# A change to a kernel

A Trainium2 kernel in raw Bass. Each change is traced through the code before it is run; then its result is given, and at the end why.

## The inputs

From the reference program:

~~~python
kernel_name = 'mk_decoder_postln_d2_seqx_r8_3a38f2'
~~~

The reference program's inputs, by name, type and shape:

~~~text
x: float32 [16, 64, 512]
ctx_4096: float32 [16, 64, 512]
mask_1x1xSxS2_ff0: float32 [1, 1, 64, 64]
L0_attn_wq: float32 [4096, 512]
L0_attn_wk: float32 [1024, 512]
L0_attn_wv: float32 [1024, 512]
L0_attn_wo: float32 [512, 4096]
L0_xattn_Wq: float32 [512, 64]
L0_xattn_Wkv: float32 [1024, 64]
L0_xattn_Wout: float32 [64, 512]
L0_xattn_b_out: float32 [64]
L0_xattn_g: float32 [1, 64, 1]
L0_ffn_gate_q: int32 [1792, 512]
L0_ffn_gate_s: float32 [1792, 4]
L0_ffn_up_q: int32 [1792, 512]
L0_ffn_up_s: float32 [1792, 4]
L0_ffn_down_q: int32 [512, 1792]
L0_ffn_down_s: float32 [512, 14]
L1_attn_w_qkv: float32 [512, 6144]
L1_attn_w_o: float32 [4096, 512]
L1_xattn_q_proj_w: float32 [4096, 512]
L1_xattn_k_proj_w: float32 [1024, 512]
L1_xattn_v_proj_w: float32 [1024, 512]
L1_xattn_o_proj_w: float32 [512, 4096]
L1_xattn_q_norm_w: float32 [128]
L1_xattn_k_norm_w: float32 [128]
L1_ffn_W_base: float32 [512, 512]
L1_ffn_b_base: float32 [512]
L1_ffn_W_gate: float32 [8, 512]
L1_ffn_W_thr: float32 [512]
L1_ffn_b_thr: float32 [1]
L1_ffn_A_w: float32 [8, 16, 512]
L1_ffn_B_w: float32 [8, 512, 16]
~~~

## The kernel

This version passes the check below. Parts that the changes do not touch are left out, as marked.

~~~python
from contextlib import ExitStack
import concourse.bass as bass
from concourse import mybir
F32 = mybir.dt.float32
F32R = mybir.dt.float32r
I32 = mybir.dt.int32
ALU = mybir.AluOpType
ACT = mybir.ActivationFunctionType
AX_X = mybir.AxisListType.X
P = 128
B, S, DM = 16, 64, 512
TOK = B * S
NT = TOK // P
KT = DM // P
NKV, G, HD = 8, 4, 128
HALF = TOK // 2
EPS = 1e-5
XH, XD = 8, 64
XW = XH * XD
# ... lines 20 to 25 left out
def wait(eng, sem, n):
    if isinstance(n, int) and n <= 0:
        return
    eng.wait_ge(sem, n)
# ... lines 30 to 36 left out
def schedule(rms, project, attend, last=True):
    split = [("WS", c) for c in range(G)]
    if not project:
        ev = [("WP", 7), ("T", 0)] if rms else [("T", 0), ("WP", 7)]
# ... lines 41 to 44 left out
    ev = [("U", 0), ("WP", 7), ("U", 1)] + split + [("U", 2), ("T", 0), ("U", 3)]
# ... lines 46 to 57 left out
    return ev if attend else [e for e in ev if e[0] not in ("WS", "T", "PV", "WO", "WP")]
# ... lines 59 to 70 left out
def program(nc, a):
    with ExitStack() as ctx:
# ... lines 73 to 76 left out
        X = keep("X", [P, NT * DM])
# ... lines 78 to 81 left out
        ident = keep("ident", [P, P])
# ... lines 83 to 89 left out
        pb = [ctx.enter_context(nc.psum_tensor(f"pb{i}", [P, 512], F32)) for i in range(8)]
        xT, cT = (xTh, xTl), (cTh, cTl)
        with ExitStack() as sa:
            def sb(name, shape, dt=F32):
                return sa.enter_context(nc.sbuf_tensor(name, shape, dt))
# ... lines 95 to 107 left out
            oth = sb("oth", [P, 2, G * P], F32R)
            otl = sb("otl", [P, 2, G * P], F32R)
            vst = sb("vst", [P, NT, HD])
            sc_sb = sb("sc_sb", [P, NT, G, S])
            probs = sb("probs", [P, NT, G, P])
            smax = sb("smax", [P, NT, G])
            ssum = sb("ssum", [P, NT, G])
            rs = sb("rs", [P, NT, G])
            rs2 = sb("rs2", [P, NT, G, 2])
            bias = sb("bias", [P, G, S])
# ... lines 118 to 121 left out
            qms = sb("qms", [P, NT, G])
            rq = sb("rq", [P, NT, G])
            norm_w = sb("norm_w", [P, 2])
            kfac = sb("kfac", [P, 1])
        with ExitStack() as sx:
            def sb(name, shape, dt=F32):
                return sx.enter_context(nc.sbuf_tensor(name, shape, dt))
            x_wraw = sb("x_wraw", [P, 2, XW])
            x_wh = sb("x_wh", [P, 2, XW], F32R)
            x_wl = sb("x_wl", [P, 2, XW], F32R)
            x_xh = sb("x_xh", [P, DM], F32R)
            x_xl = sb("x_xl", [P, DM], F32R)
            x_craw = sb("x_craw", [P, DM])
            x_ch = sb("x_ch", [P, DM], F32R)
            x_cl = sb("x_cl", [P, DM], F32R)
            x_wv = sb("x_wv", [P, 4, S])
            x_wo = sb("x_wo", [P, 4, S])
            x_woc = sb("x_woc", [P, 4, S])
            x_wos = sb("x_wos", [P, 4])
            x_u = sb("x_u", [64, XH * S])
            x_bg = sb("x_bg", [P, 2])
# ... lines 143 to 155 stand in the diff
            x_qmx = sb("x_qmx", [P, 4, XH])
            x_qs = sb("x_qs", [P, 4, XH])
            x_qr = sb("x_qr", [P, 4, XH])
            x_gt = sb("x_gt", [64, 2, 512])
# ... lines 160 to 168 left out
            def sb(name, shape, dt=F32):
                return sf.enter_context(nc.sbuf_tensor(name, shape, dt))
# ... lines 171 to 181 left out
            def sb(name, shape, dt=F32):
                return sg.enter_context(nc.sbuf_tensor(name, shape, dt))
# ... lines 184 to 203 left out
        def f32(ap):
            return ap.bitcast(F32)
        def mm3(out, w, x, start, stop):
            (w_hi, w_lo), (x_hi, x_lo) = w, x
            nc.tensor.matmul(out, w_hi, x_hi, start=start, stop=False)
            nc.tensor.matmul(out, w_hi, x_lo, start=False, stop=False)
            return nc.tensor.matmul(out, w_lo, x_hi, start=False, stop=stop)
        def xtile(t):
            return X[:, t * DM:(t + 1) * DM] if isinstance(t, int) else X[:, bass.ds(t * DM, DM)]
# ... lines 213 to 227 left out
        xt_ready = sem("xt_ready")
# ... lines 229 to 250 left out
        A = {n: sem(n) for n in names}
        for n in ("q_sq", "k_ss", "k_ms", "k_rs", "k_nrm", "kt_done", "kt_ready", "kv_free", "q_free", "ss_done", "ss_out",
                  "q_rs", "s_msk", "kf_ready"):
            A[n] = sem(n)
        ld_w = [sem(f"ld_w{c}") for c in range(6)]
# ... lines 256 to 263 stand in the diff
        gs = {n: sem("g_" + n) for n in (
            "in0", "in1", "in2", "in3", "hi", "w", "p1", "ev", "ch", "exp", "z", "zt", "zhi", "zr", "p2", "res", "xb",
            "out0", "out1", "out2", "out3")}
        def stage_end(name):
            return {"attn0": (A["x_added"], 64), "xattn0": (xs["xcp"], 8), "ffn0": (fs["add"], NF * NT),
                    "attn1": (A["x_added"], 128), "xattn1": (A["x_added"], 192)}[name]
        def dve_norm_stats(dve, name, t, src):
# ... lines 271 to 275 left out
            nc.vector.tensor_scalar(var_eps[:, t:t + 1], mv[:, t, 1:2], EPS, None, ALU.add).then_inc(ln_stat, 1)
# ... lines 277 to 281 left out
        def dve_normalise(dve, name, t, src, dst):
            dve.wait_ge(ln_rstd, 8 * LN_NORMS[name] + t + 1)
            nc.vector.tensor_scalar(dst, src, mv[:, t, 0:1], rstd[:, t:t + 1],
                                    ALU.subtract, ALU.mult).then_inc(ln_done, 1)
        def pe_transpose_tile(pe, name, t, bank, free):
            n = 8 * XT_NORMS[name]
            pe.wait_ge(ln_done, 8 * LN_NORMS[name] + t + 1)
            wait(pe, *free) if t < 2 else pe.wait_ge(xt_ready, n + t - 1)
            for k in range(KT):
                last = nc.tensor.transpose(bank[:, k * P:(k + 1) * P], X[:, t * DM + k * P:t * DM + (k + 1) * P],
                                           ident[:, :])
            last.then_inc(xt_done, 1)
        def act_transpose_tile(act, name, t, bank):
            n = 8 * XT_NORMS[name]
            act.wait_ge(xt_done, n + t + 1)
            nc.scalar.activation(xTh[:, :, t * P:(t + 1) * P], bank[:, :].rearrange("p (k n) -> p k n", k=KT),
                                 ACT.Copy).then_inc(xt_hi, 1)
        def dve_transpose_tile(dve, name, t, bank):
            n = 8 * XT_NORMS[name]
            dve.wait_ge(xt_hi, n + t + 1)
            nc.vector.tensor_tensor(xTl[:, :, t * P:(t + 1) * P], bank[:, :].rearrange("p (k n) -> p k n", k=KT),
                                    f32(xTh[:, :, t * P:(t + 1) * P]), ALU.subtract).then_inc(xt_ready, 1)
# ... lines 304 to 338 left out
        def input_quarter(n):
            half, k = n // 2, 2 * (n % 2)
            cols = slice(half * HALF, (half + 1) * HALF)
# ... lines 342 to 346 left out
        def sp_attention(sp, st):
# ... lines 348 to 355 left out
            def load_bias(i):
                if st.per_head_bias:
# ... lines 358 to 360 left out
                    sp.dma_start(bias[:, :, :].rearrange("p g s -> p (g s)"), src).then_inc(ld_b, 16)
            if st.before:
                sp.wait_ge(*stage_end(st.before))
            if st.name == "attn0":
# ... lines 365 to 370 left out
                sp.dma_start(ident[:, :], a["ident"]).then_inc(const_in, 16)
                sp.dma_start(own_half[:, :], a["own_half"]).then_inc(const_in, 16)
            if not st.per_head_bias:
                sp.dma_start(bias[:, 0, :], st.bias_in).then_inc(ld_b, 16)
# ... lines 375 to 405 left out
        def pe_attention(pe, st):
            def unit(i, u):
# ... lines 408 to 413 left out
                bank = pb[u % 2]
                w = lambda k: (wh[:, c, k, :], wl[:, c, k, :])
                if kind != "kv":
                    cols = slice(n * HALF, (n + 1) * HALF)
# ... lines 418 to 429 left out
            def scores(i, j):
# ... lines 431 to 436 left out
                bank = pb[2 + j % 2]
# ... lines 438 to 529 left out
        def act_attention(act, st):
            def unit(i, u):
                kind, g, n = st.units[u]
                if kind == "kv":
                    for m in range(2):
# ... lines 535 to 537 left out
                        nc.scalar.activation(junk[:, :], kst[:, 2 * n + m, :], ACT.Square,
                                             accum_out=kss[:, 2 * n + m:2 * n + m + 1]).then_inc(A["k_ss"], 1)
# ... lines 540 to 545 left out
                cols = slice(n * HALF, (n + 1) * HALF)
# ... lines 547 to 554 left out
            def k_scale(i, n):
                st.need(act, "kt_done", 2 * i + n + 1)
                st.need(act, "kf_ready", 1)
                nc.scalar.activation(k_sb[:, n * HALF:(n + 1) * HALF], pb[7][:, :], ACT.Copy,
                                     scale=kfac[:, 0:1]).then_inc(A["kt_ready"], 1)
# ... lines 560 to 603 left out
        def dve_attention(dve, st):
            def unit(i, u):
                kind, g, n = st.units[u]
                bank = pb[u % 2]
# ... lines 608 to 633 left out
            def scores(i, j):
                g, n = j // 2, j % 2
                bank = pb[2 + j % 2][:, :].rearrange("p (t s) -> p t s", t=4)
# ... lines 637 to 646 left out
                for h in range(2):
                    p0, p1 = 64 * h, 64 * h + 64
                    if st.rms:
                        last = nc.vector.tensor_tensor(
                            dst[p0:p1], bank[p0:p1, :, p0:p1],
                            hn(rq, g, n)[p0:p1].rearrange("p (t o) -> p t o", o=1).to_broadcast([64, 4, S]), ALU.mult)
                    else:
                        last = nc.vector.scalar_tensor_tensor(
# ... lines 655 to 677 left out
            def run(i, events):
                for kind, n in events:
# ... lines 680 to 705 left out
                    elif kind == "WS":
                        st.need(dve, "wo_hi", 4 * (i - 1) + n + 1)
                        nc.vector.tensor_tensor(wol[:, n, :], raw[:, n, :], f32(woh[:, n, :]),
                                                ALU.subtract).then_inc(A["wo_ready"], 1)
            def order(project, attend, last=True):
                ev = schedule(st.rms, project, attend, last)
# ... lines 712 to 721 left out
            if st.rms:
                dve.wait_ge(const_in, 16 * 3)
                nc.vector.scalar_tensor_tensor(kfac[:, :], norm_w[:, 0:1], HD ** -0.5, norm_w[:, 1:2],
                                               ALU.mult, ALU.mult).then_inc(A["kf_ready"], 1)
# ... lines 726 to 747 left out
        def pool_attention(pool, st):
            def split_chunk(i, c):
# ... lines 750 to 755 left out
                nc.gpsimd.tensor_scalar(hi, src, 1.0, 0.0, ALU.mult, ALU.add).then_inc(A["w_hi"], 1)
                st.need(pool, "w_hi", 6 * i + c + 1)
                nc.gpsimd.tensor_tensor(lo, src, f32(hi), ALU.subtract).then_inc(A["w_ready"], 1)
            def split_v(i, n):
# ... lines 760 to 763 left out
                nc.gpsimd.tensor_scalar(hi, src, 1.0, 0.0, ALU.mult, ALU.add).then_inc(A["v_hi"], 1)
                st.need(pool, "v_hi", 2 * i + n + 1)
                nc.gpsimd.tensor_tensor(lo, src, f32(hi), ALU.subtract).then_inc(A["v_ready"], 1)
            def normalise(i, t):
                st.need(pool, "s_rec", 8 * i + (7 if t < 4 else 8))
                st.need(pool, "t_done", 8 * (i - 1) + t + 1)
                nc.gpsimd.tensor_tensor(
# ... lines 771 to 773 left out
                    ALU.mult).then_inc(A["p_ready"], 1)
# ... lines 775 to 823 left out
                pool_split_ffn1(pool, 1)
            for t in range(NT):
                pool_norm_root(pool, st.name, t)
                if st.name == "attn0" and t == 3:
# ... lines 828 to 834 stand in the diff
        def sp_xattn(sp):
            sp.wait_ge(A["proj_done"], 96)
            sp.dma_start(x_wraw[:, :, :], a["x_wqk"]).then_inc(xs["w0"], 16)
            sp.dma_start(x_wv[:, :, :], a["x_wv"]).then_inc(xs["w1"], 16)
            sp.dma_start(x_wo[:, :, :], a["x_wo"]).then_inc(xs["w1"], 16)
            sp.dma_start(x_bg[:, :], a["x_bg"]).then_inc(xs["w2"], 16)
            sp.dma_start(x_blk[:, :], a["x_blk"]).then_inc(xs["w2"], 16)
            def load(p):
                wait(sp, xs["csp"], p)
                src = a["ctx"][p] if isinstance(p, int) else a["ctx"][bass.ds(p, 1)].rearrange("o p n -> p (o n)")
                sp.dma_start(x_craw[:, :], src).then_inc(xs["cin"], 16)
                if isinstance(p, int):
                    sp.wait_ge(*stage_end("attn0"))
                for b in range(2):
                    wait(sp, xs["g"], 2 * (p - 1) + b + 1)
                    src = a["ctxT_pair"][p, b] if isinstance(p, int) else \
                        a["ctxT_pair"][bass.ds(p, 1), b].rearrange("o p n -> p (o n)")
                    sp.dma_start(x_ct[:, b, :, :].rearrange("p k n -> p (k n)"), src).then_inc(xs[f"ctin{b}"], 16)
            load(0)
# ... lines 854 to 870 stand in the diff
        def x_end(run, prepare_ffn0=None):
            run(NT - 1, [e for e in x_steps(True, True, True) if e[0] != "SP"])
# ... lines 873 to 879 stand in the diff
            pe.wait_ge(xs["woc"], 1)
            for h in range(XH):
                r0 = 64 * (h % 2)
                last = nc.tensor.matmul(pb[h % 2][0:64, (h // 2) * S:(h // 2 + 1) * S], x_wv[r0:r0 + 64, h // 2, :],
                                        x_woc[r0:r0 + 64, h // 2, :], start=True, stop=True)
            last.then_inc(xs["u"], 1)
            pe.wait_ge(xs["w2"], 32)
            pe.wait_ge(A["s_out"], 64)
            nc.tensor.matmul(pb[2][:, 0:1], x_blk[:, :], x_bg[:, 0:1], start=True, stop=True).then_inc(xs["bm"], 1)
        def pe_xattn(pe):
            pe.wait_ge(xs["wsp"], 1)
# ... lines 891 to 934 stand in the diff
                                                    x_ekT[:, u, n, :], start=n == 0, stop=n == 3)
                        last.then_inc(xs["g"], 1)
                    elif kind == "M":
                        wait(pe, xs["gt"], 2 * q + u + 1)
                        for n in range(4):
                            last = nc.tensor.matmul(XB["gm"][:, n * P:(n + 1) * P], x_gt[0:64, u, n * P:(n + 1) * P],
                                                    x_u[0:64, n * P:(n + 1) * P], start=True, stop=True)
# ... lines 942 to 948 stand in the diff
                                                    start=(u == 0 and n == 0), stop=(u == 1 and n == 3))
# ... lines 950 to 963 stand in the diff
                        last.then_inc(xt_done, 1)
# ... lines 965 to 977 stand in the diff
            for h in range(2):
                last = nc.scalar.activation(
                    x_u[0:64, :].rearrange("p (k c o) -> p k c o", k=4, c=2)[:, :, h, :],
                    pb[h][0:64, 0:4 * S].rearrange("p (k o) -> p k o", k=4), ACT.Copy)
            last.then_inc(xs["u_out"], 1)
            act.wait_ge(xs["cin"], 16)
            nc.scalar.activation(x_ch[:, :], x_craw[:, :], ACT.Copy).then_inc(xs["chi"], 1)
            act.wait_ge(ln_done, 1)
            nc.scalar.activation(x_xh[:, :], xtile(0), ACT.Copy).then_inc(xs["xhi"], 1)
        def act_xattn(act):
            act.wait_ge(xs["bc"], 1)
            def split_high(q):
                wait(act, xs["cin"], 16 * (q + 1))
                wait(act, xs["k"], 8 * q)
                nc.scalar.activation(x_ch[:, :], x_craw[:, :], ACT.Copy).then_inc(xs["chi"], 1)
                wait(act, xs["q"], 8 * q)
# ... lines 994 to 1012 stand in the diff
                        nc.scalar.activation(x_ekT[:, b, :, s * P:(s + 1) * P],
                                             XB["kt"][:, :].rearrange("p (n d) -> p n d", n=4),
                                             ACT.Copy).then_inc(xs["ekt"], 1)
                    elif kind == "QT":
                        wait(act, xs["qt"], 8 * q + u + 1)
                        wait(act, xs["out"], 2 * (q - 1) + b + 1)
                        nc.scalar.activation(x_q[:, b, :, s * P:(s + 1) * P],
                                             XB["qt"][:, :].rearrange("p (h n) -> p h n", h=4),
                                             ACT.Copy).then_inc(xs["qcp"], 1)
                    elif kind == "G":
                        wait(act, xs["g"], 2 * q + u + 1)
                        nc.scalar.activation(x_gt[0:64, u, :], XB["gm"][0:64, :], ACT.Copy).then_inc(xs["gt"], 1)
                    elif kind == "OC":
                        wait(act, xs["out"], 2 * q + 2)
                        wait(act, xs["y"], q)
                        nc.scalar.activation(x_oc[:, :], XB["out"][:, :], ACT.Identity,
                                             bias=x_bc[:, 0:1]).then_inc(xs["oc"], 1)
# ... lines 1030 to 1036 stand in the diff
                        wait(act, xs["sd"], q + 1)
                        wait(act, xs["y"], q)
                        nc.scalar.activation(x_rd[:, :], x_sd[:, :], ACT.Exp, scale=-0.5).then_inc(xs["rd"], 1)
                    elif kind == "XT":
                        wait(act, xt_done, q + 1)
                        t0 = q * P
                        cols = slice(t0, t0 + P) if isinstance(p, int) else bass.ds(t0, P)
                        nc.scalar.activation(xTh[:, :, cols], XB["gm"][:, :].rearrange("p (k n) -> p k n", k=KT),
                                             ACT.Copy).then_inc(xt_hi, 1)
                        wait(act, ln_done, 8 + q + 1)
                        nc.scalar.activation(xtile(q), x_xn[:, :], ACT.Copy).then_inc(xs["xcp"], 1)
# ... lines 1048 to 1055 stand in the diff
                elif after == "VAR":
                    high_weight(act, 0, 2)
            x_end(run, prepare_ffn0)
        def dve_xattn_setup(dve, part):
            if part == 0:
                dve.wait_ge(xs["w1"], 32)
                nc.vector.tensor_reduce(x_wos[:, :], x_wo[:, :, :], AX_X, ALU.add).then_inc(xs["wos"], 1)
                nc.vector.memset(x_eps[:, :], EPS)
                dve.wait_ge(xs["wos"], 1)
                nc.vector.scalar_tensor_tensor(
                    x_woc[:, :, :], x_wos[:, :].rearrange("p (k o) -> p k o", o=1).to_broadcast([P, 4, S]), -1.0 / S,
                    x_wo[:, :, :], ALU.mult, ALU.add).then_inc(xs["woc"], 1)
                return
            dve.wait_ge(xs["bm"], 1)
            nc.vector.tensor_tensor(x_bc[:, :], x_bg[:, 0:1], pb[2][:, 0:1], ALU.subtract).then_inc(xs["bc"], 1)
# ... lines 1071 to 1108 stand in the diff
                        if isinstance(q, int) and q == 0:
                            dve.wait_ge(xs["zero"], 1)
                        wait(dve, xs["m"], 2 * q + u + 1)
                        wait(dve, xs["krz"], 2 * q + u + 1)
                        wait(dve, xs["out"], 2 * (q - 1) + u + 1)
                        bank = XB["gm"][:, :].rearrange("p (h o) -> p h o", h=4)
                        for h in range(2):
                            r = slice(64 * h, 64 * h + 64)
                            last = nc.vector.scalar_tensor_tensor(
                                x_m[r, :, u, 64 * u:64 * u + 64], bank[r, :, 64 * h:64 * h + 64], XD ** -0.5,
                                x_krz[r, 4 * u:4 * u + 4].rearrange("p (h o) -> p h o", o=1).to_broadcast([64, 4, S]),
                                ALU.mult, ALU.mult)
                        last.then_inc(xs["mr"], 1)
                    elif kind == "Y":
                        wait(dve, xs["rd"], q + 1)
                        nc.vector.scalar_tensor_tensor(x_y[:, :], x_oc[:, :], x_bg[:, 1:2], x_rd[:, :], ALU.mult,
                                                       ALU.mult).then_inc(xs["y"], 1)
                        wait(dve, xs["y"], q + 1)
                        nc.vector.tensor_tensor(x_r[:, :], x_y[:, :], xtile(q), ALU.add).then_inc(xs["r"], 1)
# ... lines 1128 to 1133 left out
                        nc.vector.tensor_scalar(var_eps[:, 0:1], mv[:, 0, 1:2], EPS, None,
                                                ALU.add).then_inc(ln_stat, 1)
                    elif kind == "XN":
                        dve.wait_ge(ln_rstd, 8 + q + 1)
                        nc.vector.tensor_scalar(x_xn[:, :], x_r[:, :], mv[:, 0, 0:1], rstd[:, 0:1],
                                                ALU.subtract, ALU.mult).then_inc(ln_done, 1)
                    elif kind == "XT":
                        dve.wait_ge(xt_hi, q + 1)
                        t0 = q * P
                        cols = slice(t0, t0 + P) if isinstance(p, int) else bass.ds(t0, P)
                        nc.vector.tensor_tensor(xTl[:, :, cols], XB["gm"][:, :].rearrange("p (k n) -> p k n", k=KT),
                                                f32(xTh[:, :, cols]), ALU.subtract).then_inc(xt_ready, 1)
# ... lines 1146 to 1153 stand in the diff
                        dequantise(dve, 0, c)
            x_end(run, prepare_ffn0)
        def pool_xattn_setup(pool):
            pool.wait_ge(xs["chi"], 1)
            nc.gpsimd.tensor_tensor(x_wl[:, :, :], x_wraw[:, :, :], f32(x_wh[:, :, :]),
                                    ALU.subtract).then_inc(xs["wsp"], 1)
# ... lines 1160 to 1168 stand in the diff
            def run(p, events):
                for kind, u, age in events:
                    s = u % 4
# ... lines 1172 to 1180 stand in the diff
                    elif kind == "Y":
                        pool.wait_ge(ln_stat, 8 + q + 1)
                        nc.gpsimd.tensor_tensor(rstd[:, 0:1], var_eps[:, 0:1], mhalf[:, 0:1],
# ... lines 1184 to 1193 stand in the diff
            x_end(run, prepare_ffn0)
        def sp_ffn0(sp):
            def load(i):
                for c in range(3):
                    wait(sp, fs["dq"], 3 * (i - 1) + c + 1)
                    q, s = a["f_q"], a["f_s"]
                    if isinstance(i, int):
                        q, s = q[i, c], s[i:i + 1, c].to_broadcast([P, 1024])
                    else:
                        q = q[bass.ds(i, 1), c].rearrange("o p n -> p (o n)")
                        s = s[bass.ds(i, 1), c].to_broadcast([P, 1024])
# ... lines 1205 to 1211 left out
            sp.dma_start(f_c[:, :, :], a["ctxT"][:, 0:2, :]).then_inc(fs["cin"], 16)
            sp.wait_ge(fs["c"], 2)
            sp.dma_start(f_c[:, :, :], a["ctxT"][:, 2:4, :]).then_inc(fs["cin"], 16)
            with sp.Fori(2, NF) as i:
                load(i)
        def f_gate(m, which, k):
            return slice((which * KT + k) * P, (which * KT + k + 1) * P)
        def pe_ffn0(pe, first_half):
            def step(i, units):
                for u in units:
# ... lines 1222 to 1224 left out
                    cols = slice(n * HALF, (n + 1) * HALF)
# ... lines 1226 to 1233 left out
                for t in range(NT):
                    wait(pe, fs["w"], 3 * i + 3)
                    wait(pe, fs["i"], 4 * i + (2 if t < 4 else 4))
                    wait(pe, fs["add"], 8 * i + t - 1)
# ... lines 1238 to 1246 left out
            pe.wait_ge(xt_ready, 8)
# ... lines 1248 to 1252 left out
        def high_weight(act, i, c):
# ... lines 1254 to 1258 left out
            nc.scalar.activation(f_wh[:, c, :], f_w[:, c, :], ACT.Copy).then_inc(fs["whi"], 1)
        def act_ffn0(act):
# ... lines 1261 to 1264 left out
            def high_hidden(i, u):
# ... lines 1266 to 1268 left out
                nc.scalar.activation(f_ih[:, m, n * HALF:(n + 1) * HALF], f_it[:, u % 2, :],
                                     ACT.Copy).then_inc(fs["ihi"], 1)
# ... lines 1271 to 1287 left out
        def dequantise(dve, i, c):
            wait(dve, fs[f"in{c}"], 32 * (i + 1))
            wait(dve, fs["w"], 3 * (i - 1) + c + 1)
            nc.vector.tensor_tensor(f_w[:, c, :], f_q[:, c, :], f_s[:, c, :], ALU.mult).then_inc(fs["dq"], 1)
        def dve_ffn0(dve):
            def hidden(i, u):
                wait(dve, fs["sg"], 4 * i + u + 1)
                wait(dve, fs["i"], 4 * i + u - 1)
                nc.vector.tensor_tensor(f_it[:, u % 2, :], pb[2 + u % 2][:, :], f_sg[:, u % 2, :],
                                        ALU.mult).then_inc(fs["it"], 1)
            def step(i, more, last):
# ... lines 1299 to 1304 left out
                for t in range(NT):
# ... lines 1306 to 1308 left out
                    wait(dve, fs["add"], 8 * (i - 1) + t + 1)
                    nc.vector.tensor_tensor(xtile(t), pb[4 + t % 2][:, :], xtile(t), ALU.add).then_inc(fs["add"], 1)
# ... lines 1311 to 1327 left out
        def pool_ffn0(pool):
            def low_hidden(i, u):
                n, m = u // 2, u % 2
                cols = slice(n * HALF, (n + 1) * HALF)
# ... lines 1332 to 1362 left out
        G_PARTS = [slice(KT * DM, KT * DM + KT * GC), slice(KT * DM + KT * GC, None)] + \
# ... lines 1364 to 1383 left out
        def pool_split_ffn1(pool, n):
            cols = G_PARTS[n]
# ... lines 1386 to 1447 left out
                nc.vector.tensor_copy(g_hid[:, t, :], pb[6 + t % 2][:, 0:GC]).then_inc(gs["ev"], 1)
# ... lines 1449 to 1643 left out
~~~

## The check

Each version is built for the chip and then run in the instruction-level simulator with its race detector on. The run must end, and the outputs must be finite and agree with the reference within bounds. A version can fail by a data race, a semaphore race, a deadlock, NaN or inf, wrong values, a read of memory that it has not written, or a refusal by the build. The simulator fills memory that was never written with NaN and refuses most reads of bytes that still belong to an earlier tile.

## Change 1, to the kernel above

~~~diff
--- before.py
+++ after.py
@@ -143,13 +143,12 @@
             x_bc = sb("x_bc", [P, 1])
             x_blk = sb("x_blk", [P, P])
             x_eps = sb("x_eps", [P, 1])
-            x_ek = sb("x_ek", [P, 2, 512])
+            x_ek = sb("x_ek", [P, 4, 512])
             x_e = sb("x_e", [P, 4, 512])
-            x_en = sb("x_en", [P, 2, 512])
+            x_en = sb("x_en", [P, 4, 512])
             x_ekT = sb("x_ekT", [P, 2, 4, 512])
             x_q = sb("x_q", [P, 2, 4, 512])
             x_ct = sb("x_ct", [P, 2, KT, XD])
-            x_kmx = sb("x_kmx", [P, 8])
             x_knm = sb("x_knm", [P, 8])
             x_kz = sb("x_kz", [P, 8])
             x_krz = sb("x_krz", [P, 8])
@@ -256,8 +255,8 @@
         ld_o = [sem(f"ld_o{c}") for c in range(4)]
         ld_b = sem("ld_b")
         xs = {n: sem("x_" + n) for n in (
-            "w0", "w1", "w2", "wsp", "wos", "woc", "u", "u_out", "bm", "bc", "zero", "cin", "ctin0", "ctin1", "xhi", "xsp", "chi",
-            "csp", "k", "kmax", "kneg", "kexp", "kt", "ekt", "g", "gt", "m", "krz", "mr", "q", "qmax", "qsub", "qexp",
+            "w0", "w1", "w2", "wneg", "wsp", "wos", "woc", "u", "u_out", "bm", "bc", "zero", "cin", "ctin0", "ctin1", "xhi", "xsp", "chi",
+            "csp", "k", "kneg", "kexp", "kt", "ekt", "g", "gt", "m", "krz", "mr", "q", "qmax", "qsub", "qexp",
             "qsum", "qrec", "qn", "qt", "qcp", "out", "oc", "osq", "var", "sd", "rd", "y", "r", "xcp")}
         fs = {n: sem("f_" + n) for n in (
             "in0", "in1", "in2", "dq", "whi", "w", "gu", "sg", "it", "ihi", "i", "dn", "add", "cin", "chi", "c")}
@@ -828,7 +827,7 @@
                     pool_xattn_setup(pool)
                 if st.name == "attn0" and t == 5:
                     context_low(pool, 0)
-                    first_input_low(pool)
+                    input_low(pool, 0)
                 if st.name == "xattn1" and t + 2 < len(G_PARTS):
                     pool_split_ffn1(pool, t + 2)
         XB = dict(k=(pb[0], pb[7]), q=(pb[1], pb[2]), kt=pb[3], qt=pb[4], gm=pb[5], out=pb[6])
@@ -854,17 +853,17 @@
             with sp.Fori(1, NT) as p:
                 load(p)
         def x_steps(new, mid, old):
-            ev = [("QS", 7, 1), ("XL", 0, 0), ("OUT", 0, 1), ("KT", 7, 1), ("K", 0, 0), ("Q", 0, 0), ("QT", 6, 1)]
-            ev += [("K", 1, 0), ("Q", 1, 0), ("QS", 0, 0), ("KT", 0, 0), ("QT", 7, 1), ("Y", 0, 2)]
-            ev += [("K", 2, 0), ("Q", 2, 0), ("QS", 1, 0), ("KT", 1, 0), ("G", 1, 1), ("QT", 0, 0)]
-            ev += [("XN", 0, 2)]
-            ev += [("K", 3, 0), ("Q", 3, 0), ("QS", 2, 0), ("KT", 2, 0), ("QT", 1, 0), ("M", 1, 1)]
-            ev += [("K", 4, 0), ("Q", 4, 0), ("QS", 3, 0), ("OUT", 1, 1), ("XT", 0, 2), ("KT", 3, 0), ("QT", 2, 0)]
-            ev += [("OC", 0, 1), ("K", 5, 0), ("Q", 5, 0), ("QS", 4, 0), ("KT", 4, 0), ("QT", 3, 0), ("G", 0, 0)]
-            ev += [("K", 6, 0), ("Q", 6, 0), ("QS", 5, 0), ("KT", 5, 0), ("QT", 4, 0), ("M", 0, 0)]
-            ev += [("K", 7, 0), ("Q", 7, 0), ("QS", 6, 0), ("SP", 0, -1), ("KT", 6, 0), ("QT", 5, 0), ("VAR", 0, 1)]
+            ev = [("K", 0, 0), ("RT", 0, 2), ("Q", 0, 0), ("QS", 6, 1), ("QS", 7, 1)]
+            ev += [("KT", 6, 1), ("QT", 4, 1), ("KT", 7, 1), ("QT", 5, 1), ("G", 0, 1)]
+            ev += [("K", 1, 0), ("M", 0, 1), ("Q", 1, 0), ("QS", 0, 0), ("QS", 1, 0)]
+            ev += [("KT", 0, 0), ("QT", 6, 1), ("G", 1, 1), ("KT", 1, 0), ("QT", 7, 1), ("Y", 0, 2), ("XN", 0, 2)]
+            ev += [("K", 2, 0), ("M", 1, 1), ("Q", 2, 0), ("QS", 2, 0), ("QS", 3, 0)]
+            ev += [("KT", 2, 0), ("OUT", 0, 1), ("KT", 3, 0), ("XT", 0, 2), ("QT", 0, 0)]
+            ev += [("K", 3, 0), ("SP", 0, -1), ("Q", 3, 0), ("QS", 4, 0), ("QS", 5, 0)]
+            ev += [("KT", 4, 0), ("OUT", 1, 1), ("OC", 0, 1), ("QT", 1, 0), ("KT", 5, 0), ("QT", 2, 0), ("QT", 3, 0),
+                   ("VAR", 0, 1)]
             live = {-1: new, 0: new, 1: mid, 2: old}
-            return [e for e in ev if live[e[2]] and (mid or e[0] != "XL")]
+            return [e for e in ev if live[e[2]]]
         def x_run(run):
             run(0, x_steps(True, False, False))
             run(1, x_steps(True, True, False))
@@ -873,7 +872,7 @@
             for e in x_steps(False, True, True):
                 run(NT, [e])
                 if prepare_ffn0:
-                    prepare_ffn0(e[0])
+                    prepare_ffn0(e[0], e[1])
             run(NT + 1, x_steps(False, False, True))
         def pe_xattn_setup(pe):
             pe.wait_ge(A["proj_free"], 96)
@@ -891,44 +890,50 @@
             pe.wait_ge(xs["u_out"], 1)
             def run(p, events):
                 for kind, u, age in events:
-                    b, s = u // 4, u % 4
-                    r = slice(64 * b, 64 * b + 64)
                     q = p - age
                     if kind == "K":
                         if u == 0:
                             wait(pe, xs["csp"], q + 1)
-                        wait(pe, xs["kexp"], 8 * q + u - 1)
-                        cols = slice(s * P, (s + 1) * P)
-                        mm3(XB["k"][u % 2][:, :], (x_wh[r, 1, cols], x_wl[r, 1, cols]), (x_ch[r, :], x_cl[r, :]), True,
-                            True).then_inc(xs["k"], 1)
+                        wait(pe, xs["kexp"], 8 * q + 2 * u)
+                        cols = slice(u * P, (u + 1) * P)
+                        for w_part, c_part in ((x_wh, x_ch), (x_wh, x_cl), (x_wl, x_ch)):
+                            for b in range(2):
+                                r = slice(64 * b, 64 * b + 64)
+                                last = nc.tensor.matmul(XB["k"][b][:, :], w_part[r, 1, cols], c_part[r, :],
+                                                        start=w_part is x_wh and c_part is x_ch, stop=w_part is x_wl)
+                                if w_part is x_wl:
+                                    last.then_inc(xs["k"], 1)
                     elif kind == "Q":
                         if u == 0:
                             wait(pe, xs["xsp"], q + 1)
-                        wait(pe, xs["qsub"], 8 * q + u - 1)
-                        cols = slice(s * P, (s + 1) * P)
-                        mm3(XB["q"][u % 2][:, :], (x_xh[r, cols], x_xl[r, cols]), (x_wh[r, 0, :], x_wl[r, 0, :]), True,
-                            True).then_inc(xs["q"], 1)
+                        wait(pe, xs["qsub"], 8 * q + 2 * u)
+                        cols = slice(u * P, (u + 1) * P)
+                        for x_part, w_part in ((x_xh, x_wh), (x_xh, x_wl), (x_xl, x_wh)):
+                            for b in range(2):
+                                r = slice(64 * b, 64 * b + 64)
+                                last = nc.tensor.matmul(XB["q"][b][:, :], x_part[r, cols], w_part[r, 0, :],
+                                                        start=x_part is x_xh and w_part is x_wh, stop=x_part is x_xl)
+                                if x_part is x_xl:
+                                    last.then_inc(xs["q"], 1)
                     elif kind == "KT":
                         wait(pe, xs["kexp"], 8 * q + u + 1)
                         wait(pe, xs["ekt"], 8 * q + u)
                         for n in range(4):
                             last = nc.tensor.transpose(XB["kt"][:, n * P:(n + 1) * P],
-                                                       x_ek[:, u % 2, n * P:(n + 1) * P], ident[:, :])
+                                                       x_ek[:, u % 4, n * P:(n + 1) * P], ident[:, :])
                         last.then_inc(xs["kt"], 1)
                     elif kind == "QT":
                         wait(pe, xs["qn"], 8 * q + u + 1)
                         wait(pe, xs["qcp"], 8 * q + u)
                         for n in range(4):
                             last = nc.tensor.transpose(XB["qt"][:, n * P:(n + 1) * P],
-                                                       x_en[:, u % 2, n * P:(n + 1) * P], ident[:, :])
+                                                       x_en[:, u % 4, n * P:(n + 1) * P], ident[:, :])
                         last.then_inc(xs["qt"], 1)
                     elif kind == "G":
-                        wait(pe, xs["ekt"], 8 * q + 4 * u + 4)
+                        wait(pe, xs["ekt"], 8 * q + 7 + u)
                         wait(pe, xs[f"ctin{u}"], 16 * (q + 1))
                         if u == 0:
-                            wait(pe, xt_ready, p - 1)
-                        else:
-                            wait(pe, xs["sd"], p - 1)
+                            wait(pe, xs["sd"], q)
                         wait(pe, xs["mr"], 2 * q + u)
                         for n in range(4):
                             last = nc.tensor.matmul(XB["gm"][0:64, :], x_ct[:, u, n, :],
@@ -942,7 +947,7 @@
                         last.then_inc(xs["m"], 1)
                     elif kind == "OUT":
                         wait(pe, xs["mr"], 2 * q + u + 1)
-                        wait(pe, xs["qcp"], 8 * q + 4 * u + 4)
+                        wait(pe, xs["qcp"], 8 * q + 7 + u)
                         wait(pe, xs["osq"], q)
                         for n in range(4):
                             last = nc.tensor.matmul(XB["out"][:, :], x_m[:, n, u, :], x_q[:, u, n, :],
@@ -950,14 +955,14 @@
                         last.then_inc(xs["out"], 1)
                     elif kind == "VAR":
                         wait(pe, xs["osq"], q + 1)
-                        wait(pe, xt_ready, p - 1)
-                        wait(pe, xs["mr"], 2 * NT if isinstance(p, int) and p == NT else 2 * p + 1)
+                        wait(pe, xt_ready, q)
+                        wait(pe, xs["mr"], 2 * q + 2)
                         nc.tensor.matmul(XB["gm"][:, :], x_blk[:, :], x_sq[:, :], start=True,
                                          stop=True).then_inc(xs["var"], 1)
                     elif kind == "XT":
                         wait(pe, ln_done, 8 + q + 1)
                         wait(pe, xs["sd"], q + 1)
-                        wait(pe, xs["mr"], 2 * NT if isinstance(p, int) and p > NT else 2 * p)
+                        wait(pe, xs["mr"], 2 * NT if isinstance(p, int) and p > NT else 2 * q + 4)
                         for k in range(KT):
                             last = nc.tensor.transpose(XB["gm"][:, k * P:(k + 1) * P], x_xn[:, k * P:(k + 1) * P],
                                                        ident[:, :])
@@ -965,13 +970,15 @@
             x_run(run)
             with pe.Fori(2, NT - 1) as p:
                 run(p, x_steps(True, True, True))
-            def prepare_ffn0(after):
+            def prepare_ffn0(after, u):
                 if after == "VAR":
                     pe_ffn0(pe, True)
             x_end(run, prepare_ffn0)
         def act_xattn_setup(act, part):
             if part == 0:
                 act.wait_ge(xs["w0"], 16)
+                nc.scalar.activation(x_wraw[:, 1, :], x_wraw[:, 1, :], ACT.Copy, scale=-1.0).then_inc(xs["wneg"], 1)
+                act.wait_ge(xs["wneg"], 1)
                 nc.scalar.activation(x_wh[:, :, :], x_wraw[:, :, :], ACT.Copy).then_inc(xs["chi"], 1)
                 return
             act.wait_ge(xs["u"], 1)
@@ -994,19 +1001,23 @@
                 nc.scalar.activation(x_xh[:, :], xtile(q), ACT.Copy).then_inc(xs["xhi"], 1)
             def run(p, events):
                 for kind, u, age in events:
-                    b, s = u // 4, u % 4
+                    b, s = u % 2, u // 2
                     q = p - age
                     if kind == "SP":
                         split_high(q)
                     elif kind == "K":
-                        wait(act, xs["kneg"], 8 * q + u + 1)
-                        wait(act, xs["kt"], 8 * q + u - 1)
-                        wait(act, xs["krz"], 2 * (q - 1) + b + 1)
-                        nc.scalar.activation(x_ek[:, u % 2, :], XB["k"][u % 2][:, :], ACT.Exp, bias=x_knm[:, u:u + 1],
-                                             accum_out=x_kz[:, u:u + 1]).then_inc(xs["kexp"], 1)
+                        for b in range(2):
+                            v = 2 * u + b
+                            wait(act, xs["kneg"], 8 * q + v + 1)
+                            wait(act, xs["kt"], 8 * q + v - 3)
+                            wait(act, xs["krz"], 2 * (q - 1) + b + 1)
+                            nc.scalar.activation(x_ek[:, v % 4, :], XB["k"][b][:, :], ACT.Exp, bias=x_knm[:, v:v + 1],
+                                                 scale=-1.0, accum_out=x_kz[:, 4 * b + u:4 * b + u + 1]
+                                                 ).then_inc(xs["kexp"], 1)
                     elif kind == "Q":
-                        wait(act, xs["qsub"], 8 * q + u + 1)
-                        nc.scalar.activation(x_e[:, s, :], x_e[:, s, :], ACT.Exp).then_inc(xs["qexp"], 1)
+                        for v in (2 * u, 2 * u + 1):
+                            wait(act, xs["qsub"], 8 * q + v + 1)
+                            nc.scalar.activation(x_e[:, v % 4, :], x_e[:, v % 4, :], ACT.Exp).then_inc(xs["qexp"], 1)
                     elif kind == "KT":
                         wait(act, xs["kt"], 8 * q + u + 1)
                         wait(act, xs["g"], 2 * (q - 1) + b + 1)
@@ -1030,7 +1041,7 @@
                         wait(act, xs["var"], q)
                         nc.scalar.activation(x_sq[:, :], XB["out"][:, :], ACT.Square,
                                              bias=x_bc[:, 0:1]).then_inc(xs["osq"], 1)
-                    elif kind == "VAR":
+                    elif kind == "RT":
                         wait(act, xs["var"], q + 1)
                         nc.scalar.activation(x_sd[:, :], XB["gm"][:, :], ACT.Ln,
                                              bias=x_eps[:, 0:1]).then_inc(xs["sd"], 1)
@@ -1048,8 +1059,8 @@
             x_run(run)
             with act.Fori(2, NT - 1) as p:
                 run(p, x_steps(True, True, True))
-            def prepare_ffn0(after):
-                if after == "M":
+            def prepare_ffn0(after, u):
+                if after == "M" and u == 1:
                     act.wait_ge(xs["g"], 2 * NT)
                     high_weight(act, 0, 0)
                     high_weight(act, 0, 1)
@@ -1071,38 +1082,34 @@
         def dve_xattn(dve):
             def run(p, events):
                 for kind, u, age in events:
-                    b, s = u // 4, u % 4
                     q = p - age
-                    if kind == "XL":
-                        wait(dve, xs["xhi"], q + 1)
-                        nc.vector.tensor_tensor(x_xl[:, :], xtile(q), f32(x_xh[:, :]),
-                                                ALU.subtract).then_inc(xs["xsp"], 1)
-                    elif kind == "K":
-                        wait(dve, xs["k"], 8 * q + u + 1)
-                        nc.vector.tensor_reduce(x_kmx[:, u:u + 1], XB["k"][u % 2][:, :], AX_X,
-                                                ALU.max).then_inc(xs["kmax"], 1)
-                        wait(dve, xs["kmax"], 8 * q + u + 1)
-                        wait(dve, xs["kexp"], 8 * (q - 1) + u + 1)
-                        nc.vector.tensor_scalar(x_knm[:, u:u + 1], x_kmx[:, u:u + 1], -1.0, None,
-                                                ALU.mult).then_inc(xs["kneg"], 1)
+                    if kind == "K":
+                        for b in range(2):
+                            v = 2 * u + b
+                            wait(dve, xs["k"], 8 * q + v + 1)
+                            wait(dve, xs["kexp"], 8 * (q - 1) + v + 1)
+                            nc.vector.tensor_reduce(x_knm[:, v:v + 1], XB["k"][b][:, :], AX_X,
+                                                    ALU.min).then_inc(xs["kneg"], 1)
                     elif kind == "Q":
-                        bank = XB["q"][u % 2][:, :].rearrange("p (h d) -> p h d", h=XH)
-                        wait(dve, xs["q"], 8 * q + u + 1)
-                        nc.vector.tensor_reduce(x_qmx[:, s, :], bank, AX_X, ALU.max).then_inc(xs["qmax"], 1)
-                        wait(dve, xs["qmax"], 8 * q + u + 1)
-                        wait(dve, xs["qn"], 8 * q + u - 3)
-                        nc.vector.tensor_tensor(
-                            x_e[:, s, :].rearrange("p (h d) -> p h d", h=XH), bank,
-                            x_qmx[:, s, :].rearrange("p (h o) -> p h o", o=1).to_broadcast([P, XH, XD]),
-                            ALU.subtract).then_inc(xs["qsub"], 1)
+                        for b in range(2):
+                            v = 2 * u + b
+                            bank = XB["q"][b][:, :].rearrange("p (h d) -> p h d", h=XH)
+                            wait(dve, xs["q"], 8 * q + v + 1)
+                            nc.vector.tensor_reduce(x_qmx[:, v % 4, :], bank, AX_X, ALU.max).then_inc(xs["qmax"], 1)
+                            wait(dve, xs["qmax"], 8 * q + v + 1)
+                            wait(dve, xs["qn"], 8 * q + v - 3)
+                            nc.vector.tensor_tensor(
+                                x_e[:, v % 4, :].rearrange("p (h d) -> p h d", h=XH), bank,
+                                x_qmx[:, v % 4, :].rearrange("p (h o) -> p h o", o=1).to_broadcast([P, XH, XD]),
+                                ALU.subtract).then_inc(xs["qsub"], 1)
                     elif kind == "QS":
                         wait(dve, xs["qexp"], 8 * q + u + 1)
-                        nc.vector.tensor_reduce(x_qs[:, s, :], x_e[:, s, :].rearrange("p (h d) -> p h d", h=XH), AX_X,
-                                                ALU.add).then_inc(xs["qsum"], 1)
+                        nc.vector.tensor_reduce(x_qs[:, u % 4, :], x_e[:, u % 4, :].rearrange("p (h d) -> p h d", h=XH),
+                                                AX_X, ALU.add).then_inc(xs["qsum"], 1)
                         wait(dve, xs["qsum"], 8 * q + u + 1)
-                        nc.vector.reciprocal(x_qr[:, s, :], x_qs[:, s, :]).then_inc(xs["qrec"], 1)
+                        nc.vector.reciprocal(x_qr[:, u % 4, :], x_qs[:, u % 4, :]).then_inc(xs["qrec"], 1)
                     elif kind == "G":
-                        wait(dve, xs["kexp"], 8 * q + 4 * u + 4)
+                        wait(dve, xs["kexp"], 8 * q + 7 + u)
                         wait(dve, xs["mr"], 2 * (q - 1) + u + 1)
                         nc.vector.reciprocal(x_krz[:, 4 * u:4 * u + 4], x_kz[:, 4 * u:4 * u + 4]).then_inc(xs["krz"], 1)
                     elif kind == "M":
@@ -1146,8 +1153,8 @@
             x_run(run)
             with dve.Fori(2, NT - 1) as p:
                 run(p, x_steps(True, True, True))
-            def prepare_ffn0(after):
-                if after == "M":
+            def prepare_ffn0(after, u):
+                if after == "M" and u == 1:
                     dve.wait_ge(xs["kt"], 8 * NT)
                     dve.wait_ge(xs["qt"], 8 * NT)
                     for c in range(3):
@@ -1160,9 +1167,9 @@
         def context_low(pool, q):
             wait(pool, xs["chi"], q + 2)
             nc.gpsimd.tensor_tensor(x_cl[:, :], x_craw[:, :], f32(x_ch[:, :]), ALU.subtract).then_inc(xs["csp"], 1)
-        def first_input_low(pool):
-            pool.wait_ge(xs["xhi"], 1)
-            nc.gpsimd.tensor_tensor(x_xl[:, :], xtile(0), f32(x_xh[:, :]), ALU.subtract).then_inc(xs["xsp"], 1)
+        def input_low(pool, q):
+            wait(pool, xs["xhi"], q + 1)
+            nc.gpsimd.tensor_tensor(x_xl[:, :], xtile(q), f32(x_xh[:, :]), ALU.subtract).then_inc(xs["xsp"], 1)
         def pool_xattn(pool):
             pool.wait_ge(*stage_end("attn0"))
             nc.gpsimd.memset(x_m[:, :, :, :], 0.0).then_inc(xs["zero"], 1)
@@ -1172,9 +1179,9 @@
                     q = p - age
                     if kind == "QS":
                         wait(pool, xs["qrec"], 8 * q + u + 1)
-                        wait(pool, xs["qt"], 8 * q + u - 1)
+                        wait(pool, xs["qt"], 8 * q + u - 3)
                         nc.gpsimd.tensor_tensor(
-                            x_en[:, u % 2, :].rearrange("p (h d) -> p h d", h=XH),
+                            x_en[:, s, :].rearrange("p (h d) -> p h d", h=XH),
                             x_e[:, s, :].rearrange("p (h d) -> p h d", h=XH),
                             x_qr[:, s, :].rearrange("p (h o) -> p h o", o=1).to_broadcast([P, XH, XD]),
                             ALU.mult).then_inc(xs["qn"], 1)
@@ -1184,10 +1191,11 @@
                                                 ALU.pow).then_inc(ln_rstd, 1)
                     elif kind == "SP":
                         context_low(pool, q)
+                        input_low(pool, q)
             x_run(run)
             with pool.Fori(2, NT - 1) as p:
                 run(p, x_steps(True, True, True))
-            def prepare_ffn0(after):
+            def prepare_ffn0(after, u):
                 if after == "VAR":
                     low_weight(pool, 0, 0)
                     low_weight(pool, 0, 1)
~~~

### Trace

1. The diff, hunk by hunk:
 - SBUF: `x_ek` and `x_en` go from 2 to 4 slots (+4 KiB each per partition), and `x_kmx` goes.
 - Semaphores: `wneg` is added and `kmax` removed, so the count is unchanged.
 - Pool's `first_input_low` becomes `input_low(pool, q)`.
 - `x_steps` is reordered. K and Q have four units of two halves, SP sits between K 3 and Q 3, and both G and both M have age 1. XL goes and RT is new.
 - `prepare_ffn0` takes `u`.
 - PE: K and Q interleave row halves into pb[0]/pb[7] and pb[1]/pb[2]. The waits of G, OUT, VAR and XT change.
 - ACT: weight slice 1 of `x_wraw` is negated in place. K loops over `b` with `scale=-1.0`, and RT does the Ln.
 - DVE: K takes a min straight into `x_knm`, Q loops over `b`, and G waits on `8 * q + 7 + u`.
 - Pool: the QS slot and the `qt` wait change, and SP adds `input_low`.

2. Space. The two buffers add 8192 bytes and 32 are removed. The other scopes are left out, so no total can be formed. `x_wraw` through `x_eps`, the buffers filled during attn0, are declared before `x_ek` and do not move.

3. Is the sign of K right? `x_wraw[:, 1, :]` is negated after `w0`, and `act.wait_ge(xs["wneg"], 1)` precedes its next read. Pool's `x_wl` waits for `chi` 1, which follows that. The banks hold -K, the min of -K is -max K, and `scale=-1.0` with that bias gives exp(K - max K). `accum_out` at `4 * b + u` matches the reciprocal over `4 * u:4 * u + 4`, where G's `u` is the half. The arithmetic holds.

4. PE K and Q. For each bank the order is hi*hi with start, hi*lo, then lo*hi with stop. The two halves use different banks, so neither start clears the other's bits. `wait(pe, xs["kexp"], 8 * q + 2 * u)` covers both banks' earlier readers. PE matmuls complete in program order by the Trainium skill's TensorE page, so the two increments of `k` come in order.

5. Slots of `x_ek`. ACT waits `kt >= 8q + v - 3`, which is the transpose of v - 4. For K 1 (v = 2, 3) that is KT 6 and KT 7 of the previous tile, listed before K 1. For K 3 it is KT 2 and KT 3 of this tile, also listed before. The reuse is ordered.

6. Slots of `x_en`. Pool waits `qt >= 8q + u - 3`. QS 5 needs `8q + 2`, that is QT 1, which is listed after QS 5. Does PE need QS 5 before QT 1? PE passes K 3, Q 3, KT 4 and OUT 1 first, and none of these waits for `qn` of unit 5. Pool is only delayed.

7. SP between K 3 and Q 3. ACT's split waits `q >= 8(p+1)`, so it needs PE's Q 3. That needs `qsub >= 8p + 6`, which DVE gives from Q 2 without ACT's SP. `input_low` then runs after `xhi`, which follows the last reads of `x_xl`. That path closes by the `q` wait.

8. Bank pb[5] (gm). G 0 of q waits `sd >= q`, so RT has read the previous VAR. XT waits `mr >= 2q + 4`, the M 1 of the next tile. VAR waits `xt_ready >= q` and `mr >= 2q + 2`. Each user follows the previous reader.

9. The `krz` wait in ACT's K. The new line is `wait(act, xs["krz"], 2 * (q - 1) + b + 1)` for b = 0 and 1 inside the same unit. Only DVE's G increments `krz`, through `.then_inc(xs["krz"], 1)`, and both G events now have age 1.
 At p = 0 the values are -1 and 0, and `wait` returns at once. All four K units, KT 0 to 5 and QT 0 to 3 can run, leaving `ekt` at 6, `kexp` at 8 and `qcp` at 4.

10. At p = 1, `x_steps(True, True, False)` begins K 0, Q 0, QS 6, QS 7, KT 6, QT 4, KT 7, QT 5, G 0, K 1, M 0, Q 1, QS 0, QS 1, KT 0, QT 6, G 1.
 ACT at K 0, b = 0 needs `krz >= 1`; at b = 1 it needs `krz >= 2`.
 Can DVE supply 1? DVE's K 0 needs `k` 9 and 10, and PE's K 0 waits only for `csp` and `kexp >= 8`, which is met. DVE's Q 0 needs `qn` 5 and 6, from Pool's QS 4 and QS 5 at p = 0. QS 6 and QS 7 need `qexp` 7 and 8, given by ACT's Q 3 at p = 0. G 0 needs `kexp >= 7`, so `krz` becomes 1 and ACT's b = 0 runs.

11. Can DVE supply 2? That is G 1 of q = 0, which in DVE's order comes after K 1. DVE's K 1 waits `k >= 8 + 2 + 1 = 11`, which is PE's K 1. PE's K 1 waits `kexp >= 8 + 2 = 10`. `kexp` stands at 9 after ACT's b = 0, and the tenth increment is ACT's b = 1 itself, held on `krz >= 2`.
 PE does not even reach K 1. KT 7 of q = 0 waits `ekt >= 7`, which is ACT's KT 6, queued behind ACT's K 0.
 The cycle is ACT K 0 b = 1, then DVE G 1, then DVE K 1, then PE K 1 (and KT 7), then ACT K 0 b = 1.

12. Could anything break this cycle? The removed order had b = `u // 4`, with G 0 at age 0, and the wait for the second half's `krz` first came at K 4, after G 1 (age 1) in the list. There the same expression was satisfiable. Now the second half is touched in the first unit. ACT runs its queue strictly in order, as the Trainium skill's PSUM page states for ScalarE and VectorE, so neither ACT's later KT 6 nor DVE's later G 1 can pass the blocked instruction. p = 1 is a Python integer, so the wait is emitted with the value 2.

13. The tail. `prepare_ffn0` triggers at M with `u == 1`, after G 1, KT 7 and QT 7 in the list, so its waits on `g`, `kt` and `qt` have their producers earlier. It is never reached.

14. Weighing. The buffers, banks, sign and slot reuse hold on the printed lines, while the sum of space stays unseen. The `krz` wait at tile 1 forms a cycle on every schedule, before any output of the cross-attention. The forecast is a deadlock among ACT, DVE and PE.

Verdict before the run: it deadlocks (chance of passing: 3 in 100).

### Result

The version deadlocked.

~~~text
DeadlockException: Deadlock detected!
simulate(): machine quiescent with 22 timeline(s) still parked — deadlock:
  core 0 I-12371: parked on SemWait { wait: SyncWait { sync_type: semaphore, id: 204, ant_name: Some("x_qrec"), wait_mode: sem_ge_imm, wait_value: Some(9), wait_reg: None }, receive_overhead_ns: 8 }
  core 0 I-216: parked on SemWait { wait: SyncWait { sync_type: semaphore, id: 194, ant_name: Some("x_g"), wait_mode: sem_ge_reg, wait_value: None, wait_reg: Some("SP_tmp_213") }, receive_overhead_ns: 0 }
  core 0 I-2180: parked on SemWait { wait: SyncWait { sync_type: semaphore, id: 193, ant_name: Some("x_ekt"), wait_mode: sem_ge_imm, wait_value: Some(7), wait_reg: None }, receive_overhead_ns: 29 }
  core 0 I-7262: parked on SemWait { wait: SyncWait { sync_type: semaphore, id: 197, ant_name: Some("x_krz"), wait_mode: sem_ge_imm, wait_value: Some(2), wait_reg: None }, receive_overhead_ns: 8 }
[cut]
~~~

## Trying a fix

Step 11 names the cycle: ACT's `x_krz` 2 and PE's `x_ekt` 7 match it, Pool's `x_qrec` 9 and SP's `x_g` follow; DVE's line is cut. DVE can take both reciprocals at G 0, before K 1; delaying only ACT's wait would let `x_kz` be overwritten.

~~~diff
--- before.py
+++ after.py
@@ -1109,8 +1109,10 @@
                         wait(dve, xs["qsum"], 8 * q + u + 1)
                         nc.vector.reciprocal(x_qr[:, u % 4, :], x_qs[:, u % 4, :]).then_inc(xs["qrec"], 1)
-                    elif kind == "G":
-                        wait(dve, xs["kexp"], 8 * q + 7 + u)
-                        wait(dve, xs["mr"], 2 * (q - 1) + u + 1)
-                        nc.vector.reciprocal(x_krz[:, 4 * u:4 * u + 4], x_kz[:, 4 * u:4 * u + 4]).then_inc(xs["krz"], 1)
+                    elif kind == "G" and u == 0:
+                        for b in range(2):
+                            wait(dve, xs["kexp"], 8 * q + 7 + b)
+                            wait(dve, xs["mr"], 2 * (q - 1) + b + 1)
+                            nc.vector.reciprocal(x_krz[:, 4 * b:4 * b + 4],
+                                                 x_kz[:, 4 * b:4 * b + 4]).then_inc(xs["krz"], 1)
                     elif kind == "M":
                         if isinstance(q, int) and q == 0:
~~~

At tile 1 `kexp` already stands at 8 when DVE reaches G 0, so `krz` reaches 2 without ACT's K 0. The `krz` totals stay two per tile, and M 1 of the tile before has already read `x_krz`, so the earlier write overwrites nothing live. No buffer grows. The remaining risk is what the deadlock hid: the unseen space total, the aliasing of the feed-forward buffers at the tail, and the reordered waits on pb[5]. These look sound where printed, so a pass is likely. Chance of passing: 83 in 100.

The patched version passed the check.

The run confirms that the cycle is gone and that the outputs agree; the patched version was not run on a chip. The patch cures the fault: DVE takes both reciprocals at G 0, after all eight `kexp` of the tile and before K 1. ACT's K 0 still waits for DVE's Q 0, QS 6 and QS 7. The start of DVE's K 0, before its `k` wait, would break the cycle too, but no K 0 follows the last tile, so that tile's reciprocals would need another place in the tail. No hunk was tested alone.

## Why change 1 failed

The rule is that an instruction may not wait for an increment that its producer's queue places behind work needing that same instruction. It is from the code plus the Trainium skill's PSUM page: ScalarE and VectorE queues are strict FIFO, so the same cyclic waits would hang a chip (not run). Before the change, the second half of `krz` was first awaited at K 4, after G 1 of the previous tile.

The trace in hindsight. Steps 9 to 11 decided it, and they hold: their counts agree with the code. The space total left open in step 2 rested on left-out scopes; the run reached simulation, so the build did not refuse it, and the deadlock did not hide that total as the section on the fix says. The sign, slot and bank arguments of steps 3 to 8 are not tested by this deadlock. The patched version keeps those lines, except that both reciprocals of step 3 are taken at G 0, and it passes in the simulator.

To carry over. When units of a pipeline schedule are merged or reordered, recompute each cross-engine wait at the first trip where it becomes positive, and check that its producer does not stand behind work that needs the waiting instruction.
